# A change to a kernel

A Trainium2 kernel in raw Bass. Each change is traced through the code before it is run; then its result is given, and at the end why.

## The inputs

From the reference program:

~~~python
kernel_name = 'mk_lm_tower_d1_tok_ids256_r4_841f17'
~~~

The reference program's inputs, by name, type and shape:

~~~text
x: int32 [32, 128]
itok_BS_0_255: int32 [32, 128]
itok_BS_0_511: int32 [32, 128]
itok_BS_0_127: int32 [32, 128]
itok_BS_0_63: int32 [32, 128]
itok_BS_0_3: int32 [32, 128]
L0_tok_E_et: float32 [64, 16]
L0_tok_E_fc: float32 [64, 16]
L0_tok_E_sc: float32 [128, 16]
L0_tok_E_of: float32 [128, 16]
L0_tok_E_tt: float32 [64, 16]
L0_tok_E_rc: float32 [4, 16]
L0_tok_W: float32 [64, 96]
L0_tok_b: float32 [64]
L0_tok_gamma: float32 [64]
L0_tok_beta: float32 [64]
L0_attn_Q: float32 [8, 64, 64]
L0_attn_E: float32 [8, 64, 64]
L0_ffn_gamma: float32 [64]
L0_ffn_beta: float32 [64]
L0_ffn_Wr: float32 [64, 8]
L0_ffn_br: float32 [8]
L0_ffn_W1: float32 [8, 64, 128]
L0_ffn_b1: float32 [8, 128]
L0_ffn_W2: float32 [8, 128, 64]
L0_ffn_b2: float32 [8, 64]
~~~

## The kernel

This version passes the check below. Parts that the changes do not touch are left out, as marked.

~~~python
from contextlib import ExitStack
import concourse.bass as bass
from concourse import mybir
P = 128
ALU = mybir.AluOpType
ACT = mybir.ActivationFunctionType
AX = mybir.AxisListType
F32 = mybir.dt.float32
F16 = mybir.dt.float16
BF16 = mybir.dt.bfloat16
I32 = mybir.dt.int32
RMAX = bass.bass_isa.ReduceOp.max
class Steps:
    def __init__(self, eng, sem, base=0, per_iteration=None):
        self.eng, self.sem, self.base, self.n, self.per = eng, sem, base, 0, per_iteration
    def done(self, instruction):
        instruction.then_inc(self.sem, 1)
        self.n += 1
    def settle(self):
        self.eng.wait_ge(self.sem, self.base + self.n)
    def close(self):
        assert self.per is None or self.n == self.per, (self.n, self.per)
def lm_tower(nc, idx, tables, W, b, gamma, beta, Q, E, fgamma, fbeta, Wr, br, W1, b1, W2, b2, out):
    B, S = idx[0].shape
    N = B * S
    NT = N // P
    TG = 4
    NG = NT // TG
    GC = TG * P
    TR = 2 * TG
    D, KW = W.shape
    EMB = KW // len(tables)
    H = Q.shape[0]
    NX, _, FH = W1.shape
    HP = H // 2
    NC = 4
    EPS = 1e-5
    LIFT = (16.0, 1024.0, 1024.0)
# ... lines 39 to 41 left out
    with ExitStack() as ctx:
        def sb(name, shape, dt=F32):
            return ctx.enter_context(nc.sbuf_tensor(name, shape, dt))
        def sem(name):
            return ctx.enter_context(nc.semaphore(name))
        bank = [ctx.enter_context(nc.psum_tensor(f"bank{i}", [P, 512], F32)) for i in range(8)]
# ... lines 48 to 51 left out
        causal_q = sb("causal_q", [P, P])
        ones = sb("ones", [P, P])
        sel = sb("sel", [96, NC * P], BF16)
        row_i = sb("row_i", [P, NC], I32)
# ... lines 56 to 143 left out
        both = sb("both", [P, TR, NX])
# ... lines 145 to 177 left out
        q_done = sem("q_done"); qh_ready = sem("qh_ready"); q_used = sem("q_used")
# ... lines 179 to 191 left out
        N_WGT = 16 * 11
        ROUTE = 19
        OM_BANK = [0, 1, 2, 0, 1, 2, 0, 1]
        def q_bank(g, n):
            return bank[(3, 4, 7, 5)[n]] if isinstance(g, int) and g == 0 else bank[4]
        def a_bank(g, t):
            return bank[0] if isinstance(g, int) and g >= NG - 2 and t == 2 else bank[3]
        def tiles(g):
            return bass.ds(g * TG, TG)
        def wait(eng, s, value):
            if not isinstance(value, int) or value > 0:
                eng.wait_ge(s, value)
        @block.sync
        def _(sp):
            sp.wait_ge(emb_zero, 1)
            for n, (t, (c, r)) in enumerate(zip(tables, place)):
                v = t.shape[0]
                sp.dma_start(emb[r:r + v, c, n * EMB:(n + 1) * EMB], t).then_inc(s_emb, 16)
            for n, a in enumerate(idx):
                sp.dma_start(idx_i[n:n + 1, :], a.rearrange("(a b) s -> a (b s)", a=1)).then_inc(s_idx, 16)
            sp.dma_start(q_raw[0:D, :, :], Q.rearrange("h i j -> i h j")).then_inc(s_q, 16)
            sp.dma_start(q_raw[D:P, :, :], Q.rearrange("h i j -> i h j")).then_inc(s_q, 16)
            sp.dma_start(gam[:, :], gamma.rearrange("(a n) -> a n", a=1).broadcast_to([P, D])).then_inc(s_gam, 16)
            sp.dma_start(bet[:, :], beta.rearrange("(a n) -> a n", a=1).broadcast_to([P, D])).then_inc(s_gam, 16)
            sp.dma_start(e_raw[:, :, :], E.rearrange("h i j -> i h j")).then_inc(s_wgt, 16)
            for a in range(2):
                sp.dma_start(w1_raw[a * D:a * D + D, :, :], W1.rearrange("e d f -> d e f")).then_inc(s_wgt, 16)
                sp.dma_start(wr_raw[a * D:a * D + D, :], Wr).then_inc(s_wgt, 16)
                sp.dma_start(fg[a * D:a * D + D, :], fgamma.rearrange("(d a) -> d a", a=1)).then_inc(s_wgt, 16)
            sp.dma_start(fb[0:D, :], fbeta.rearrange("(d a) -> d a", a=1)).then_inc(s_wgt, 16)
            sp.dma_start(b1_raw[:, :], b1).then_inc(s_wgt, 16)
            sp.dma_start(br_raw[:, :], br.rearrange("(a n) -> a n", a=1)).then_inc(s_wgt, 16)
            sp.dma_start(w2[:, :, :], W2.rearrange("e f d -> f e d")).then_inc(s_wgt, 16)
            sp.wait_ge(b2_zero, 1)
            for k in (0, 8, 32, 40, 64, 72):
                sp.dma_start(b2_raw[k:k + NX, :], b2).then_inc(s_b2, 16)
            out_v = out.rearrange("(g t) p d -> p g t d", t=TG)
            res_v = res[:, :, :].rearrange("p (g t) d -> p g t d", t=TG)
            with sp.Fori(0, NG) as g:
                sp.wait_ge(res_ready, g + 1)
                sp.dma_start(out_v[:, bass.ds(g, 1), :, :].rearrange("p g t d -> p (g t) d"),
                             res_v[:, bass.ds(g, 1), :, :].rearrange("p g t d -> p (g t) d")).then_inc(s_out, 16)
            sp.wait_ge(s_out, 16 * NG)
        @block.gpsimd
        def _(pool):
            st = Steps(pool, pool_step)
            def link(ins):
                st.done(ins)
                st.settle()
            def select(a, pattern, base, slope, compare=ALU.not_equal, fill=1.0):
                link(pool.affine_select(out=a, in_=a, compare_op=compare, fill=fill, base=base, pattern=pattern,
                                        channel_multiplier=slope))
            pool.memset(emb[:, :, :], 0.0).then_inc(emb_zero, 1)
            link(pool.memset(ones[:, :], 1.0))
            pool.sem_inc(s_ones, 1)
            link(pool.memset(ident[:, :], 0.0))
# ... lines 248 to 264 left out
            def convert(k):
                x = slice(2 * k * GC, 2 * (k + 1) * GC)
                pool.tensor_copy(idx_b[0:6, x], idx_i[:, x]).then_inc(idx_more, 1)
# ... lines 268 to 282 left out
            def over(a, g):
                return a[:, g * TG:(g + 1) * TG].unsqueeze(2).broadcast_to([P, TG, D])
# ... lines 285 to 299 left out
                def f(k):
                    return hstats[:, g * TG:(g + 1) * TG, k]
# ... lines 302 to 319 left out
            def normal(g):
                pool.wait_ge(rstd_ready, g - 1)
                wait(pool, s_ready, g)
                pool.wait_ge(s32_ready, g)
                pool.tensor_tensor(sn[:, :, :], h[:, g * TG:(g + 1) * TG, :], over(mean, g), ALU.subtract).then_inc(sn_step, 1)
                pool.wait_ge(sn_step, g - 1)
                pool.tensor_tensor(sn[:, :, :], sn[:, :, :], over(rstd, g), ALU.mult).then_inc(sn_ready, 1)
            def keep(g, u):
                pool.wait_ge(sn_ready, g - 1)
                pool.wait_ge(a_done, (g - 1) * TG)
                pool.tensor_copy(s32[:, u, :, :], sn[:, :, :]).then_inc(s32_ready, 1)
# ... lines 331 to 350 left out
                def f(k):
                    return stats[:, x:y, k]
                def step(ins):
                    lc.done(ins)
                    lc.settle()
# ... lines 356 to 390 left out
        def _(dve):
            st = Steps(dve, dve_setup)
            def link(ins):
                st.done(ins)
                st.settle()
            def row(a):
                return a.rearrange("p a d -> p (a d)")
# ... lines 398 to 423 left out
            def one_hot(g, u):
                for c in range(NC):
                    if c == 0:
                        dve.wait_ge(spread, g * NC + 1)
                        src = bank[0][:, :]
                    else:
                        dve.wait_ge(copied, g * 3 + c)
                        src = idx_c[:, u, c, :]
                    dve.tensor_scalar(hot[:, u, c, :], src, row_id[:, c:c + 1], None, ALU.is_equal).then_inc(hot_ready, 1)
            def z_moments(g):
                dve.wait_ge(z_read, g + 2)
                for t in range(TG):
                    tt = bass.ds(g * TG + t, 1)
                    dve.bn_stats(row(stats[:, tt, :]), row(z[:, tt, :])).then_inc(z_stats, 1)
            def scales(x, y):
                link(dve.tensor_scalar(peak_all[:, x:y], peak_all[:, x:y], 1e-30, None, ALU.max))
                link(dve.tensor_scalar(pow2[:, x:y].bitcast(I32), peak_all[:, x:y].bitcast(I32), 0x7F800000, None,
                                       ALU.bitwise_and))
                link(dve.reciprocal(up[:, x:y], pow2[:, x:y]))
                for k in range(x, y):
                    dve.tensor_scalar(up[:, k:k + 1], up[:, k:k + 1], LIFT[k], None, ALU.mult).then_inc(scale_ready, 1)
                    st.done(dve.tensor_scalar(down[:, k:k + 1], pow2[:, k:k + 1], 1.0 / LIFT[k], None, ALU.mult))
                st.settle()
# ... lines 447 to 459 left out
                def f(k):
                    return stats[:, a:b, k]
# ... lines 462 to 472 left out
            def over(a, x, y):
                return a[:, x:y].unsqueeze(2).broadcast_to([P, y - x, D])
            def add_eps(x, y):
                dve.tensor_scalar(tmp[:, x:y], var[:, x:y], EPS, None, ALU.add).then_inc(batch_var, 1)
            def embed_scalars(x, y, root, n):
                dve.wait_ge(batch_sd, root)
                dve.reciprocal(rstd1[:, x:y], tmp2[:, x:y]).then_inc(ln1_ready, 1)
                dve.wait_ge(ln1_ready, n)
            def h_moments(g):
                wait(dve, h_ready, g)
                for t in range(TG):
                    tt = bass.ds(g * TG + t, 1)
                    dve.bn_stats(row(hstats[:, tt, :]), row(h[:, tt, :])).then_inc(h_stats, 1)
            def first_normal(g):
                x, y = g * TG, (g + 1) * TG
                ch.done(dve.tensor_tensor(s32[:, g, :, :], h[:, x:y, :], over(mean, x, y), ALU.subtract))
                ch.settle()
                dve.tensor_tensor(s32[:, g, :, :], s32[:, g, :, :], over(rstd, x, y), ALU.mult).then_inc(s32_ready, 1)
                dve.wait_ge(s32_ready, g + 1)
                twice = s32[:, g, :, :].unsqueeze(2).broadcast_to([P, TG, 2, D])
                wait(dve, t_done, g)
                ch.done(dve.tensor_copy(s16[:, :, 0:2, :], twice))
                ch.settle()
                dve.tensor_tensor(s16[:, :, 2:4, :], twice, s16[:, :, 0:2, :], ALU.subtract).then_inc(s_ready, 1)
            NA = (NG - 4) * TG
# ... lines 498 to 534 left out
            def mask(g, t):
                wait(dve, a_done, (g - 1) * TG + t + 1)
                dve.wait_ge(om_done, g * TG + t + 1)
                for n in (2 * t, 2 * t + 1):
                    dve.tensor_tensor(om8[:, n, :, :], bank[5 + OM_BANK[n]][:, :].rearrange("p (h t) -> p h t", t=P),
                                      causal_q[:, :].unsqueeze(1).broadcast_to([P, HP, P]), ALU.mult).then_inc(om_ready, 1)
            def back(g, src):
                dve.wait_ge(back_done, g + 1)
                dve.tensor_tensor(h[:, tiles(g), :], h[:, tiles(g), :],
                                  src.rearrange("p (t d) -> p t d", d=D), ALU.add).then_inc(back_ready, 1)
            def sum_stats(g):
                dve.wait_ge(back_ready, g + 1)
                for t in range(TG):
                    tt = bass.ds(g * TG + t, 1)
                    dve.bn_stats(row(stats[:, tt, :]), row(h[:, tt, :])).then_inc(h2_stats, 1)
            def deviation(g):
                dve.wait_ge(sd_ready, g - 1)
                dve.reciprocal(rstd[:, tiles(g)], sd[:, tiles(g)]).then_inc(rstd_ready, 1)
            def s_lower(g):
                dve.wait_ge(s_hi_ready, g - 1)
                dve.tensor_tensor(s16[:, :, 2:4, :], sn[:, :, :].unsqueeze(2).broadcast_to([P, TG, 2, D]),
                                  s16[:, :, 0:2, :], ALU.subtract).then_inc(s_ready, 1)
            def q_lower(g, u, n):
                dve.wait_ge(qh_ready, g * HP + n + 1)
                dve.tensor_tensor(ql[:, u, n, :], q_bank(g, n)[:, :], qh[:, u, n, :], ALU.subtract).then_inc(q_used, 1)
            def expert_input(g, u):
                dve.wait_ge(xn_ready, g + 1)
                dve.wait_ge(x_hi, g + 1)
                dve.tensor_tensor(x16[:, u, :, 1, :], z[:, tiles(g), :], x16[:, u, :, 0, :],
                                  ALU.subtract).then_inc(x_ready, 1)
# ... lines 565 to 567 left out
                def wide(a):
                    return a[:, :].unsqueeze(2).broadcast_to([P, TR, NX])
# ... lines 570 to 617 left out
            def attend(g, u, first=False):
                left = NG - 1 - g if isinstance(g, int) else NG
                mask(g, 0)
                if left == 0:
                    dve.wait_ge(w1_hi_ready, 2)
                    dve.scalar_tensor_tensor(out=w1_lo[:, :, :], in0=w1_raw[:, :, :], scalar=up[:, 1:2],
                                             in1=w1_hi[:, :, :], op0=ALU.mult, op1=ALU.subtract).then_inc(w1_ready, 1)
                    dve.scalar_tensor_tensor(out=wr_lo[:, :], in0=wr_raw[:, :], scalar=up[:, 2:3],
                                             in1=wr_hi[:, :], op0=ALU.mult, op1=ALU.subtract).then_inc(w1_ready, 1)
                if left >= 1:
                    q_lower(g + 1, 1 - u, 0)
                if left >= 2:
                    deviation(g + 2)
                mask(g, 1)
                if left >= 1:
                    q_lower(g + 1, 1 - u, 1)
                if left == 1:
                    dve.wait_ge(s_amax, 2)
                    scales(1, 3)
                if left == 0:
                    expert_input(0, 0)
                mask(g, 2)
                if left >= 1:
                    q_lower(g + 1, 1 - u, 2)
                if not first:
                    back(g - 1, bank[1][:, 256:512])
                if left == 0:
                    expert_input(1, 1)
                if left >= 2:
                    s_lower(g + 2)
                if left >= 3:
                    h_moments(g + 3)
                mask(g, 3)
                if left >= 1:
                    q_lower(g + 1, 1 - u, 3)
                if left and not first:
                    sum_stats(g - 1)
# ... lines 655 to 693 left out
            def finish(g):
                dve.wait_ge(fin_done, g + 1)
                dve.tensor_tensor(res[:, tiles(g), :], h[:, tiles(g), :],
                                  bank[7][:, 0:256].rearrange("p (t d) -> p t d", d=D), ALU.add).then_inc(res_ready, 1)
            def gated(g, e, first=False):
                dve.wait_ge(hid_ready, g * NX + e + 1)
                dve.wait_ge(w_done, g * NX + e + 1)
                if not first:
                    dve.wait_ge(y_part, (g - 1) * NX + e + 1)
                dve.tensor_tensor(hw[:, e, :], hid[:, e, :], bank[3 + e % 2][:, :], ALU.mult).then_inc(hw_ready, 1)
                if e == 4 and not first:
                    finish(g - 1)
            SLOTS = {5: (0, 2), 6: (2, 5), 7: (5, 7), 8: (7, 10), 9: (10, 12), 10: (12, 15), 11: (15, 17), 12: (17, 19)}
            def experts(p, first=False, more=True):
                for n in range(2 * NX):
                    if more and n < 2:
                        expert_input(p * 2 + 2 + n, n)
                    gated(p * 2 + n // NX, n % NX, first and n < NX)
                    if more and n in SLOTS:
                        for k in range(*SLOTS[n]):
                            route(p + 1, k, bank[2])
            experts(0, first=True)
            with dve.Fori(1, NG // 2 - 1) as p:
                experts(p)
            experts(NG // 2 - 1, more=False)
            finish(NG - 1)
        @block.scalar
        def _(act):
            act.dma_start(w_raw[:, :], W).then_inc(s_w, 16)
            act.dma_start(wT[KW:KW + 1, :], b.rearrange("(a n) -> a n", a=1)).then_inc(s_emb, 16)
            act.wait_ge(s_ones, 1)
            act.activation(tmp2[:, 0:1], ones[:, 0:1], ACT.Sqrt)
            for c in range(NC):
                act.wait_ge(pe_embT, c + 1)
                act.activation(embT[:, c, :], bank[1 + c][0:KW + 1, 0:P],
                               ACT.Copy).then_inc(embT_ready if c < NC - 1 else zT_read, 1)
            act.wait_ge(s_idx, 96)
            act.wait_ge(idx_zero, 1)
            for g in range(2):
                act.activation(idx_b[0:6, g * GC:(g + 1) * GC], idx_i[:, g * GC:(g + 1) * GC],
                               ACT.Copy).then_inc(idx_ready, 1)
            def copies(g, u, first=False):
                for c in range(1, NC):
                    if not first:
                        act.wait_ge(hot_ready, (g - 2) * NC + c + 1)
                    act.wait_ge(spread, g * NC + c + 1)
                    act.activation(idx_c[:, u, c, :], bank[c][:, :], ACT.Copy).then_inc(copied, 1)
            def zT_copy(g, u):
                act.wait_ge(zt_done, g + 1)
                act.activation(zT[:, u, :], bank[4 + u][:, :], ACT.Copy).then_inc(zT_read, 1)
            def z_copy(g):
                act.wait_ge(z_done, g + 1)
                act.activation(z[:, tiles(g), :], bank[6][:, 0:TG * D].rearrange("p (t d) -> p t d", d=D),
                               ACT.Copy).then_inc(z_read, 1)
            copies(0, 0, True)
            copies(1, 1, True)
            act.wait_ge(scale_ready, 1)
            act.activation(q_hi[:, :], q_raw[:, :, :].rearrange("p h j -> p (h j)"), ACT.Copy,
                           scale=up[:, 0:1]).then_inc(q_hi_ready, 1)
            with act.Fori(1, NG // 2 - 1) as i:
                for u in range(2):
                    zT_copy(i * 2 + u - 2, u)
                    copies(i * 2 + u, u)
                    z_copy(i * 2 + u - 2)
            def root(n, x, y):
                act.wait_ge(batch_var, n)
                act.activation(tmp2[:, x:y], tmp[:, x:y], ACT.Sqrt).then_inc(batch_sd, 1)
            NA = (NG - 4) * TG
            zT_copy(NG - 4, 0)
            copies(NG - 2, 0)
            z_copy(NG - 4)
            zT_copy(NG - 3, 1)
            root(1, 0, NA)
            copies(NG - 1, 1)
            z_copy(NG - 3)
            zT_copy(NG - 2, 0)
            z_copy(NG - 2)
            zT_copy(NG - 1, 1)
            root(2, 0, 2 * TG)
            def deviation(g):
                act.wait_ge(var_ready, g - 1)
                act.activation(sd[:, tiles(g)], var[:, tiles(g)], ACT.Sqrt).then_inc(sd_ready, 1)
            def sT_copy(g, u):
                act.wait_ge(t_done, g + 1)
                wait(act, q_done, (g - 1) * HP)
                act.activation(sTm[:, u, :], bank[0][:, 0:256].bitcast(F16), ACT.Copy).then_inc(sTm_ready, 1)
                wait(act, om_done, (g - 1) * TG)
                act.activation(sTh[:, u, :], bank[0][:, 256:512].bitcast(F16), ACT.Copy).then_inc(sT_ready, 1)
                act.activation(sTl[:, u, :], bank[1][:, 0:256].bitcast(F16), ACT.Copy).then_inc(sT_ready, 1)
            def s_upper(g):
                act.wait_ge(sn_ready, g - 1)
                act.wait_ge(t_done, g)
                act.activation(s16[:, :, 0:2, :], sn[:, :, :].unsqueeze(2).broadcast_to([P, TG, 2, D]),
                               ACT.Copy).then_inc(s_hi_ready, 1)
            def q_upper(g, u, n):
                act.wait_ge(q_done, g * HP + n + 1)
                wait(act, om_done, (g - 1) * TG)
                act.activation(qh[:, u, n, :], q_bank(g, n)[:, :], ACT.Copy).then_inc(qh_ready, 1)
            def a_copy(g, t):
                act.wait_ge(a_done, g * TG + t + 1)
                wait(act, r_done, g)
                act.activation(aT[:, :, t * P:(t + 1) * P], a_bank(g, t)[:, :].rearrange("p (a t) -> p a t", t=P),
                               ACT.Copy).then_inc(a_ready, 1)
            def r_copy(g):
                act.wait_ge(r_done, g + 1)
                act.activation(rT[:, :], bank[2][:, :], ACT.Copy).then_inc(bank2_read, 1)
            def attend(g, u, first=False):
                left = NG - 1 - g if isinstance(g, int) else NG
                if left >= 1:
                    q_upper(g + 1, 1 - u, 0)
                if left >= 2:
                    deviation(g + 2)
                if not first:
                    r_copy(g - 1)
                if left >= 1:
                    q_upper(g + 1, 1 - u, 1)
                if left == 0:
                    x_upper(0, 0)
                    x_upper(1, 1)
                a_copy(g, 0)
                if left >= 2:
                    s_upper(g + 2)
                if left >= 1:
                    q_upper(g + 1, 1 - u, 2)
                a_copy(g, 1)
                if left >= 1:
                    q_upper(g + 1, 1 - u, 3)
                if left == 0:
                    xT_copy(0, bank[4])
                a_copy(g, 2)
                if left == 0:
                    xT_copy(1, bank[4])
                if left >= 2:
                    sT_copy(g + 2, u)
                a_copy(g, 3)
            sT_copy(0, 0)
            z_copy(NG - 1)
            for n in range(HP):
                q_upper(0, 0, n)
            sT_copy(1, 1)
            attend(0, 0, first=True)
            root(3, NA, NT)
            act.wait_ge(pe_bias, 1)
            act.activation(w1_raw[:, :, :], w1_raw[:, :, :], ACT.Copy, scale=fg[:, 0:1]).then_inc(w1_scaled, 1)
            act.activation(wr_raw[:, :], wr_raw[:, :], ACT.Copy, scale=fg[:, 0:1]).then_inc(w1_scaled, 1)
            with act.Fori(0, (NG - 4) // 2) as i:
                for u in (1, 0):
                    attend(i * 2 + (1 if u else 2), u)
            attend(NG - 3, 1)
            attend(NG - 2, 0)
            act.wait_ge(batch_sd, 3)
            act.activation(tmp2[:, 0:1], ones[:, 0:1], ACT.Gelu)
            act.wait_ge(scale_ready, 3)
            act.activation(wr_hi[:, :], wr_raw[:, :], ACT.Copy, scale=up[:, 2:3]).then_inc(w1_hi_ready, 1)
            act.activation(w1_hi[:, :, :], w1_raw[:, :, :], ACT.Copy, scale=up[:, 1:2]).then_inc(w1_hi_ready, 1)
            def x_upper(g, u):
                act.wait_ge(xn_ready, g + 1)
                wait(act, xt_done, g - 1)
                act.activation(x16[:, u, :, 0, :], z[:, tiles(g), :], ACT.Copy).then_inc(x_hi, 1)
            def xT_copy(g, src):
                act.wait_ge(xt_done, g + 1)
                act.activation(xT[:, bass.ds(g * GC, GC)], src[:, 0:256].bitcast(F16), ACT.Copy).then_inc(xT_ready, 1)
            def tanh_gap(p):
                act.wait_ge(dve_gate, p * ROUTE + 9)
                act.activation(tanh[:, :], gap[:, :], ACT.Tanh, scale=0.5).then_inc(tanh_ready, 1)
            attend(NG - 1, 1)
            def gelu(g, e, first=False):
                act.wait_ge(hid_done, g * NX + e + 1)
                if not first:
                    act.wait_ge(hw_ready, (g - 1) * NX + e + 1)
                act.activation(hid[:, e, :], bank[e % 2][:, :], ACT.Gelu, bias=b1_f[:, e:e + 1],
                               scale=down[:, 1:2]).then_inc(hid_ready, 1)
            def gT_copy(g, u):
                act.wait_ge(gt_done, g + 1)
                wait(act, w_done, (g - 1) * NX)
                act.activation(gT[:, u, :], bank[7][0:96, 256:512].bitcast(F16), ACT.Copy).then_inc(gT_ready, 1)
            def yT_copy(g, u):
                act.wait_ge(y_part, (g + 1) * NX)
                wait(act, fin_done, g)
                act.activation(yT[:, :], bank[5 + u][:, :], ACT.Copy).then_inc(yT_ready, 1)
            def experts(p, first=False, more=True):
                for n in range(2 * NX):
                    u, e = n // NX, n % NX
                    g = p * 2 + u
                    start = first and u == 0
                    if start and e == 0:
                        x_upper(2, 0)
                        gelu(0, 0, True)
                        r_copy(NG - 1)
                        tanh_gap(0)
                        continue
                    if more and n in ((4, 6) if start else (2, 4)):
                        xT_copy(g + 2 + (n == (6 if start else 4)), bank[2])
                    if more and n == NX + 2:
                        tanh_gap(p + 1)
                    if more and n < 2:
                        x_upper(p * 2 + 2 + n, n)
                    gelu(g, e, start)
                    if start and e == 2:
                        gT_copy(0, 0)
                    if e == 1 and not start:
                        yT_copy(g - 1, 1 - u)
                    if n == (7 if start else 6) or (more and n == 2 * NX - 2):
                        gT_copy(g + 1, 1 - u)
            experts(0, first=True)
            with act.Fori(1, NG // 2 - 1) as p:
                experts(p)
            experts(NG // 2 - 1, more=False)
            yT_copy(NG - 1, 1)
        @block.tensor
        def _(pe):
            def stay_warm(n):
                for _ in range(n):
                    pe.matmul(bank[7][:, 0:P], ones[:, :], ones[:, :], start=True, stop=True)
            pe.wait_ge(w_sum, 1)
            pe.wait_ge(s_ones, 1)
            pe.matmul(bank[0][:, 0:1], ones[0:D, :], w_abs[:, :], start=True, stop=True).then_inc(pe_wabs, 1)
            stay_warm(0)
            pe.wait_ge(s_id, 1)
            pe.wait_ge(s_emb, 16 * 7)
            pe.wait_ge(one_ready, 1)
            for c in range(NC):
                pe.transpose(bank[1 + c][0:KW + 1, 0:P], emb[:, c, :], ident[:, :]).then_inc(pe_embT, 1)
            pe.wait_ge(w_ready, 1)
            pe.transpose(bank[5][0:KW, 0:D], w_pos[:, :], ident[0:D, 0:D]).then_inc(pe_embT, 1)
            stay_warm(0)
            pe.wait_ge(embT_ready, 4)
            pe.wait_ge(zT_read, 1)
            for c in range(NC):
                mm = pe.matmul(bank[6][:, c * D:(c + 1) * D], embT[:, c, :], wT[:, :], start=True, stop=True)
            mm.then_inc(pe_tab, 1)
            def spread_idx(g, first=False):
                for c in range(NC):
                    if not first:
                        if c == 0:
                            pe.wait_ge(hot_ready, (g - 1) * NC + 1)
                        else:
                            pe.wait_ge(copied, (g - 1) * 3 + c)
                    pe.matmul(bank[c][:, :], sel[:, c * P:(c + 1) * P],
                              idx_b[:, g * GC:(g + 1) * GC] if isinstance(g, int) else idx_b[:, bass.ds(g * GC, GC)],
                              start=True, stop=True).then_inc(spread, 1)
            def look_up(g, u):
                pe.wait_ge(hot_ready, (g + 1) * NC)
                wait(pe, zT_read, g)
                for c in range(NC):
                    pe.matmul(bank[4 + u][:, :], tab[:, c, 0:2, :].rearrange("p k d -> p (k d)"), hot[:, u, c, :],
                              start=(c == 0), stop=False)
                for c in range(NC):
                    o = c % 2 * D
                    mm = pe.matmul(bank[4 + u][o:o + D, :], tab[:, c, 2, :], hot[:, u, c, :],
                                   start=False, stop=(c >= NC - 2))
                mm.then_inc(zt_done, 1)
            def fold_z(g, u):
                pe.wait_ge(zT_read, g + 2)
                pe.wait_ge(z_read, g + 1)
                for t in range(TG):
                    mm = pe.matmul(bank[6][:, t * D:(t + 1) * D], zT[:, u, t * P:(t + 1) * P], fold[:, :],
                                   start=True, stop=True)
                mm.then_inc(z_done, 1)
            pe.wait_ge(idx_ready, 1)
            pe.wait_ge(s_sel, 1)
            spread_idx(0, True)
            stay_warm(0)
            pe.wait_ge(idx_ready, 2)
            spread_idx(1)
            pe.wait_ge(tab_ready, 1)
            look_up(0, 0)
            pe.wait_ge(fold_ready, 1)
            with pe.Fori(1, NG // 2 - 1) as i:
                pe.wait_ge(idx_more, i)
                for u in range(2):
                    spread_idx(i * 2 + u)
                    fold_z(i * 2 + u - 2, u)
                    look_up(i * 2 + u - 1, 1 - u)
            pe.wait_ge(idx_more, NG // 2 - 1)
            spread_idx(NG - 2)
            fold_z(NG - 4, 0)
            look_up(NG - 3, 1)
            spread_idx(NG - 1)
            fold_z(NG - 3, 1)
            look_up(NG - 2, 0)
            fold_z(NG - 2, 0)
            look_up(NG - 1, 1)
            def turn(g):
                pe.wait_ge(s_ready, g + 1)
                wait(pe, back_ready, g - 2)
                wait(pe, sT_ready, 2 * g)
                for dst, k in ((bank[0][:, 0:256], 1), (bank[0][:, 256:512], 0), (bank[1][:, 0:256], 2)):
                    for t in range(TG):
                        mm = pe.transpose(dst[:, t * 64:(t + 1) * 64].bitcast(F16),
                                          s16[:, t, k:k + 2, :].rearrange("p k d -> p (k d)"), ident16[:, :])
                mm.then_inc(t_done, 1)
            def project(g, u, n):
                pe.wait_ge(sTm_ready, g + 1)
                wait(pe, q_used, g * HP + n if not isinstance(g, int) or g > 0 else 0)
                for k, w in enumerate((q_hi, q_lo)):
                    mm = pe.matmul(q_bank(g, n)[:, :], w[:, n * P:(n + 1) * P], sTm[:, u, :],
                                   start=(k == 0), stop=(k == 1))
                mm.then_inc(q_done, 1)
            def omega(g, u, t):
                wait(pe, om_ready, g * 2 * TG + [0, 1, 3, 5][t])
                if t == 0:
                    pe.wait_ge(sT_ready, 2 * (g + 1))
                    pe.wait_ge(q_used, (g + 1) * HP)
                tt = slice(t * P, (t + 1) * P)
                for k, (sx, qx) in enumerate(((sTh, qh), (sTh, ql), (sTl, qh))):
                    for par in range(2):
                        r = slice(par * D, par * D + D)
                        mm = pe.matmul(bank[5 + OM_BANK[2 * t + par]][:, :], sx[r, u, tt], qx[r, u, :, tt],
                                       start=(k == 0), stop=(k == 2))
                mm.then_inc(om_done, 1)
            def weigh(g, u, t):
                if t == 0:
                    pe.wait_ge(s32_ready, g + 1)
                free = t - 1 if isinstance(g, int) and g >= NG - 2 and t >= 2 else t
                wait(pe, a_ready, g * TG + free)
                pe.wait_ge(om_ready, (g * TG + t + 1) * 2)
                for par in range(2):
                    mm = pe.matmul(a_bank(g, t)[par * D:par * D + D, :], s32[:, u, t, :],
                                   om8[:, 2 * t + par, :, :].rearrange("p a t -> p (a t)"), start=True, stop=True)
                mm.then_inc(a_done, 1)
            def mix(g):
                pe.wait_ge(a_ready, (g + 1) * TG)
                pe.wait_ge(bank2_read, g + 1)
                for n in range(HP):
                    o = n % 2 * D
                    mm = pe.matmul(bank[2][o:o + D, :], eT[:, n, :], aT[:, n, :], start=(n < 2), stop=(n >= 2))
                mm.then_inc(r_done, 1)
            def back(g, dst):
                pe.wait_ge(bank2_read, g + 2)
                for t in range(TG):
                    mm = pe.matmul(dst[:, t * D:(t + 1) * D], rT[:, t * P:(t + 1) * P], fold[:, :],
                                   start=True, stop=True)
                mm.then_inc(back_done, 1)
            def turn_x(g, u, dst):
                pe.wait_ge(x_ready, g + 1)
                wait(pe, xT_ready, g)
                for t in range(TG):
                    mm = pe.transpose(dst[:, t * 64:(t + 1) * 64].bitcast(F16),
                                      x16[:, u, t, :, :].rearrange("p k d -> p (k d)"), ident16[:, :])
                mm.then_inc(xt_done, 1)
            def logits(g, u, p, dst):
                pe.wait_ge(xT_ready, g + 1)
                wait(pe, dve_gate, p * ROUTE - (ROUTE - 1))
                for t in range(TG):
                    o = dst[:, 256 + (u * TG + t) * NX:256 + (u * TG + t + 1) * NX]
                    x = xT[:, bass.ds(g * GC + t * P, P)]
                    pe.matmul(o, x, wr_hi[:, :], start=True, stop=False)
                    mm = pe.matmul(o, x, wr_lo[:, :], start=False, stop=True)
                mm.then_inc(lg_done, 1)
            def hidden(g, e):
                wait(pe, hid_ready, g * NX + e - 1)
                rhs = xT[:, g * GC:(g + 1) * GC] if isinstance(g, int) else xT[:, bass.ds(g * GC, GC)]
                for k, w in enumerate((w1_hi, w1_lo)):
                    mm = pe.matmul(bank[e % 2][:, :], w[:, e, :], rhs, start=(k == 0), stop=(k == 1))
                mm.then_inc(hid_done, 1)
            def attend(g, u, first=False):
                left = NG - 1 - g if isinstance(g, int) else NG
                omega(g, u, 0)
                if left >= 1:
                    project(g + 1, 1 - u, 0)
                if not first:
                    mix(g - 1)
                omega(g, u, 1)
                if left >= 1:
                    project(g + 1, 1 - u, 1)
                weigh(g, u, 0)
                if not first:
                    back(g - 1, bank[1][:, 256:512])
                omega(g, u, 2)
                if left >= 1:
                    project(g + 1, 1 - u, 2)
                weigh(g, u, 1)
                if left == 0:
                    turn_x(0, 0, bank[4])
                omega(g, u, 3)
                if left >= 1:
                    project(g + 1, 1 - u, 3)
                if left == 0:
                    pe.wait_ge(w1_ready, 2)
                    logits(0, 0, 0, bank[4])
                weigh(g, u, 2)
                if left >= 2:
                    turn(g + 2)
                if left == 0:
                    turn_x(1, 1, bank[4])
                weigh(g, u, 3)
                if left == 0:
                    logits(1, 1, 0, bank[4])
                    hidden(0, 0)
            def fold_beta():
                pe.wait_ge(s_wgt, N_WGT)
                pe.wait_ge(beta_ready, 1)
                pe.transpose(bank[2][:, 0:NX], b1_raw[:, :], ident[0:NX, 0:NX])
                for e in range(NX):
                    pe.matmul(bank[2][:, NX + e:NX + e + 1], w1_raw[0:D, e, :], fb[0:D, 0:1], start=True, stop=True)
                pe.matmul(bank[2][:, 2 * NX:3 * NX], beta_row[:, :], wr_raw[0:D, :], start=True, stop=False)
                pe.matmul(bank[2][:, 2 * NX:3 * NX], ones[0:1, :], br_raw[:, :], start=False, stop=True)
                for n in range(HP):
                    mm = pe.transpose(bank[2][:, 256 + n * D:256 + (n + 1) * D],
                                      e_raw[:, 2 * n:2 * n + 2, :].rearrange("p h d -> p (h d)"), ident[0:D, 0:D])
                mm.then_inc(pe_bias, 1)
            fold_beta()
            stay_warm(4)
            turn(0)
            pe.wait_ge(q_ready, 1)
            fold_z(NG - 1, 1)
            for n in range(HP):
                project(0, 0, n)
            turn(1)
            pe.wait_ge(z_read, NG + 1)
            attend(0, 0, first=True)
            with pe.Fori(0, (NG - 4) // 2) as i:
                for u in (1, 0):
                    attend(i * 2 + (1 if u else 2), u)
            for g in range(NG - 3, NG):
                attend(g, g % 2)
            mix(NG - 1)
            pe.wait_ge(back_ready, NG - 1)
            hidden(0, 1)
            back(NG - 1, bank[6][:, 0:256])
            def turn_gate(g, p):
                pe.wait_ge(dve_gate, (p + 1) * ROUTE)
                wait(pe, res_ready, g - 1)
                for t in range(TG):
                    src = gate16[:, bass.ds(g * TG + t, 1), :, :, :].rearrange("p a x y e -> p (a x y e)")
                    mm = pe.transpose(bank[7][0:96, 256 + t * 64:256 + (t + 1) * 64].bitcast(F16), src, ident16[:, :])
                mm.then_inc(gt_done, 1)
            def spread_gate(g, u, e):
                if e == 0:
                    pe.wait_ge(gT_ready, g + 1)
                wait(pe, hw_ready, g * NX + e - 1)
                pe.matmul(bank[3 + e % 2][:, :], sel_w[:, e, :], gT[:, u, :], start=True, stop=True).then_inc(w_done, 1)
            def outer(g, u, e):
                pe.wait_ge(hw_ready, g * NX + e + 1)
                o = e % 2 * D
                if e == 0:
                    wait(pe, yT_ready, g - 1)
                    pe.matmul(bank[5 + u][0:D, :], b2_p[:, :], gT[:, u, :], start=True, stop=False)
                mm = pe.matmul(bank[5 + u][o:o + D, :], w2[:, e, :], hw[:, e, :], start=(e == 1), stop=(e >= NX - 2))
                mm.then_inc(y_part, 1)
            def finish(g):
                pe.wait_ge(yT_ready, g + 1)
                for t in range(TG):
                    mm = pe.matmul(bank[7][:, t * D:(t + 1) * D], yT[:, t * P:(t + 1) * P], fold[:, :],
                                   start=True, stop=True)
                mm.then_inc(fin_done, 1)
            def experts(p, first=False, more=True):
                if first:
                    hidden(0, 2)
                    turn_gate(0, 0)
                    hidden(0, 3)
                for n in range(2 * NX):
                    u, e = n // NX, n % NX
                    g = p * 2 + u
                    start = first and u == 0
                    if not start:
                        hidden(g, e)
                    elif 2 <= e < NX - 2:
                        hidden(g, e + 2)
                    spread_gate(g, u, e)
                    if e >= 2:
                        outer(g, u, e - 2)
                    elif not start:
                        outer(g - 1, 1 - u, NX - 2 + e)
                    if more and n in (1, 3):
                        turn_x(g + 2 + n // 2, n // 2, bank[2])
                    if more and n in (2, 4):
                        logits(g + 1 + n // 2, n // 2 - 1, p + 1, bank[2])
                    if e == 4 and not start:
                        finish(g - 1)
                    if n == 6:
                        turn_gate(g + 1, p)
                    if more and n == 2 * NX - 2:
                        turn_gate(g + 1, p + 1)
            pe.wait_ge(b2_ready, 3)
            pe.wait_ge(gate_zero, 1)
            experts(0, first=True)
            with pe.Fori(1, NG // 2 - 1) as p:
                experts(p)
            experts(NG // 2 - 1, more=False)
            outer(NG - 1, 1, NX - 2)
            outer(NG - 1, 1, NX - 1)
            finish(NG - 1)
_INS = ['x', 'itok_BS_0_255', 'itok_BS_0_511', 'itok_BS_0_127', 'itok_BS_0_63', 'itok_BS_0_3',
        'L0_tok_E_et', 'L0_tok_E_fc', 'L0_tok_E_sc', 'L0_tok_E_of', 'L0_tok_E_tt', 'L0_tok_E_rc',
        'L0_tok_W', 'L0_tok_b', 'L0_tok_gamma', 'L0_tok_beta', 'L0_attn_Q', 'L0_attn_E',
        'L0_ffn_gamma', 'L0_ffn_beta', 'L0_ffn_Wr', 'L0_ffn_br', 'L0_ffn_W1', 'L0_ffn_b1', 'L0_ffn_W2', 'L0_ffn_b2']
def kernel(**inputs):
    import numpy as _np
    import concourse.bacc as _bacc
    from concourse import mybir as _mybir
    from concourse.bass_utils import run_bass_kernel_spmd as _run
    nc = _bacc.Bacc("TRN2", target_bir_lowering=False, num_devices=1)
    arrays, args = {}, []
    for name in _INS:
        a = _np.ascontiguousarray(inputs[name])
        arrays[f"in_{name}_dram"] = a
        args.append(nc.dram_tensor(f"in_{name}_dram", a.shape, _mybir.dt.from_np(a.dtype), kind="ExternalInput").ap())
    B, S = inputs['x'].shape
    D = inputs['L0_tok_W'].shape[0]
    out = nc.dram_tensor("out_dram", (B, S, D), _mybir.dt.float32, kind="ExternalOutput").ap()
    lm_tower(nc, args[0:6], args[6:12], *args[12:], out)
    r = _run(nc, [arrays], core_ids=[0])
    return r.results[0]["out_dram"]
~~~

## The check

Each version is built for the chip and then run in the instruction-level simulator with its race detector on. The run must end, and the outputs must be finite and agree with the reference within bounds. A version can fail by a data race, a semaphore race, a deadlock, NaN or inf, wrong values, a read of memory that it has not written, or a refusal by the build. The simulator fills memory that was never written with NaN and refuses most reads of bytes that still belong to an earlier tile. The race detector takes semaphore waits and drains, with what follows from them, as order. Queue order serves between TensorE's matmuls and transposes, except in the row-tile case below; on another engine it does not order a compute instruction's write after an earlier compute instruction's read, whatever the distance. It also counts as data races, when nothing orders them, two engines on one PSUM bank and 32-partition quadrant, reads included; two matmuls from different row tiles of one tiling mode into one bank and quadrant; and two Pool instructions in which different Q7 cores both read or both write the same 16 partitions, the cores being counted from each operand's start partition. A wait on an engine's compute instruction covers its earlier compute instructions. Most reads of SBUF or PSUM bytes last written under another tensor's name are refused, padding included.

## Change 1, to the kernel above

~~~diff
--- before.py
+++ after.py
@@ -1093,14 +1093,16 @@
                     mm = pe.transpose(bank[2][:, 256 + n * D:256 + (n + 1) * D],
                                       e_raw[:, 2 * n:2 * n + 2, :].rearrange("p h d -> p (h d)"), ident[0:D, 0:D])
                 mm.then_inc(pe_bias, 1)
+            stay_warm(4)
             fold_beta()
-            stay_warm(4)
+            stay_warm(0)
             turn(0)
             pe.wait_ge(q_ready, 1)
             fold_z(NG - 1, 1)
             for n in range(HP):
                 project(0, 0, n)
             turn(1)
+            stay_warm(6)
             pe.wait_ge(z_read, NG + 1)
             attend(0, 0, first=True)
             with pe.Fori(0, (NG - 4) // 2) as i:
~~~

### Trace

1. The hunk makes three edits, all in `block.tensor`.
   - (a) `stay_warm(4)` now stands before `fold_beta()`. It is four matmuls of `ones` by `ones` into `bank[7][:, 0:P]`.
   - (b) The `stay_warm(4)` after `fold_beta()` becomes `stay_warm(0)`, which emits nothing.
   - (c) A new `stay_warm(6)` sits between `turn(1)` and `pe.wait_ge(z_read, NG + 1)`. It is six more matmuls into `bank[7][:, 0:P]`.
   - No semaphore, shape or tag changes.

2. Operands of (a): `ones` is [P, P] F32, written by Pool's `memset`. That write is followed by `st.settle()` and `pool.sem_inc(s_ones, 1)`. PE passes `pe.wait_ge(s_ones, 1)` at its start, so the read is covered. The output is 128 fp32 columns, 512 bytes, inside one 2 KiB bank, with `start=True, stop=True`.

3. Does (a) meet another user of bank 7? The matmuls no longer follow the `s_wgt` and `beta_ready` waits inside `fold_beta`. PE's instructions before that point write banks 0 to 3 (`spread_idx`), 4 and 5 (`look_up`), 6 (`fold_z`) and 1 to 6 in setup. None leaves a result in bank 7 for a reader. ACT's printed reads up to there are banks 1 to 4, then 4, 5 and 6. The first result produced in bank 7 is `project(0, 0, 2)`, later on PE. Edit (a) closes on that.

4. Edit (b) removes four matmuls that carried no increment, so no wait loses its count. `turn(0)` still has its own `pe.wait_ge(s_ready, g + 1)`. Nothing consumes the old warm output.

5. Edit (c), facts. `q_bank` returns `bank[(3, 4, 7, 5)[n]]` for g = 0, so n = 0, 1, 2, 3 go to banks 3, 4, 7 and 5. `project(0, 0, 2)` therefore writes all 512 columns of bank 7 and increments `q_done` to 3. Its two readers are:
   - ACT, `q_upper(0, 0, 2)`: `act.wait_ge(q_done, 3)`, then it copies `q_bank(0, 2)[:, :]` to `qh` and raises `qh_ready` to 3.
   - DVE, `q_lower(0, 0, 2)`: `dve.wait_ge(qh_ready, 3)`, then it subtracts from the same bank and raises `q_used` to 3.

   PE goes on to `project(0, 0, 3)`, `turn(1)` and then the six warm matmuls, which overwrite columns 0 to 127 of bank 7.

6. Is there a wait on PE between `project(0, 0, 2)` and the warm matmuls that implies those reads are over?
   - `project(0, 0, 3)` waits `sTm_ready >= 1`. Its `q_used` wait is given 0 and is dropped.
   - `turn(1)` waits `s_ready >= 2`. `back_ready` at -1 is dropped. It also waits `sT_ready >= 2`.
   - `sT_ready` reaches 2 in `sT_copy(0, 0)`. ACT issues that before `z_copy(NG - 1)` and the four `q_upper(0, 0, n)`, so it says nothing about them.
   - `z_read >= NG + 1` comes after the warm matmuls. Even if earlier, `z_copy(NG - 1)` precedes `q_upper` on ACT.

7. That leaves `s_ready >= 2`. Its second increment is the last instruction of DVE's `first_normal(1)`, which itself waits only `t_done >= 1`, given by `turn(0)`. It would cover `q_lower(0, 0, 2)` only if DVE issued that before `first_normal(1)`. The call sequence lies in left-out lines. Nothing in `first_normal(1)` needs `q_used` or `qh_ready`: it needs `h`, `mean`, `rstd` and a free `s16`, free as soon as `turn(0)` is done. The printed waits thus give no order to the bank 7 reads.

8. Where does the code itself release bank 7? In `omega(g, u, 0)`: `pe.wait_ge(q_used, (g + 1) * HP)`, with value 4 for g = 0. This precedes the first `omega` writes to bank 5 and, at t = 1 with `OM_BANK[2]` = 2, bank 7. The new matmuls stand ahead of that wait, in `attend(0, 0, first=True)`.

9. Consequence: the write can meet ACT's or DVE's read. The Trainium skill's PSUM page says two engines on one bank and quadrant at once collide, without arbitration, and readers mostly get wrong data. Should the warm write land before the read, columns 0 to 127 of Q for head pair 2 would be 128.0, a sum of 128 ones. So values are also at risk. Later PE users of bank 7 are safe by queue order.

10. Weighing: (a) and (b) close. Edit (c) overwrites `project(0, 0, 2)`'s result in bank 7 before the `q_used` wait that frees it. The one possible cover is an unseen DVE order. No wait cycle or build refusal arises. Forecast: a data race on bank 7 between the six warm matmuls on PE and the reads in `q_upper(0, 0, 2)` and `q_lower(0, 0, 2)`, reported ahead of any wrong values.

Verdict before the run: it fails with a data race (chance of passing: 10 in 100).

### Result

The version failed with a data race.

~~~text
PsumBankConflict: PSUM bank conflict (core 0): Activation READ(bank7) and the earlier PE WRITE(bank7) both use PSUM bank 7, partitions 0-31, and nothing orders them: the earlier instruction is PE instruction #192 and engine Activation is only synchronized with PE instructions through #175.
Prior Instruction I-2922 :  PE Matmult out=[dt.float32@bank7_set:[[512, 128], [1, 128]]] in=[dt.float32@ones_set:[[128, 128], [1, 128]], dt.float32@ones_set:[[128, 128], [1, 128]]] start_tensor_calc=True stop_tensor_calc=True tile_size=(128, 128) tile_position=(0, 0) 
Current Instruction I-2072 : ACT Activation wait:S[q_done]>=3 out=[dt.float16@qh_set+1024:[[4096, 128], [1, 512]]] in=[dt.float32@bank7_set:[[512, 128], [1, 512]], 0, 1, 0] func=ActivationFunctionType.Copy  update:S[qh_ready]++1
~~~

## Trying a fix

Step 8 found this fault: the warm write, PE instruction #192, precedes any wait that frees bank 7, while `q_upper(0, 0, 2)`, waiting `q_done` >= 3, knows PE only through #175. The fill needs a free bank. Bank 6 is free once `z_read` reaches NG + 1.

~~~diff
--- before.py
+++ after.py
@@ -903,7 +903,7 @@
         @block.tensor
         def _(pe):
-            def stay_warm(n):
+            def stay_warm(n, dst=bank[7]):
                 for _ in range(n):
-                    pe.matmul(bank[7][:, 0:P], ones[:, :], ones[:, :], start=True, stop=True)
+                    pe.matmul(dst[:, 0:P], ones[:, :], ones[:, :], start=True, stop=True)
             pe.wait_ge(w_sum, 1)
             pe.wait_ge(s_ones, 1)
@@ -1103,6 +1103,6 @@
                 project(0, 0, n)
             turn(1)
-            stay_warm(6)
             pe.wait_ge(z_read, NG + 1)
+            stay_warm(6, bank[6])
             attend(0, 0, first=True)
             with pe.Fori(0, (NG - 4) // 2) as i:
~~~

`z_copy(NG - 1)` is the last reader of bank 6, and `omega(0, 0, 0)` already relies on the same `z_read` wait to overwrite that bank with `start=True`. The six matmuls hold all four Q banks intact and add no increment or new wait, so no count changes and no deadlock arises. The remaining risk is a left-out reader of bank 6, or of bank 7 near edit (a), which is unlikely. Chance of passing: 94 in 100.

The patched version passed the check.

The pass confirms that the three edited places together clear the reported race and bring no other failure in this check; it was not run on a chip. This cures the fault. It gives up the fill before the `z_read` wait. The forecast's "is the last reader of bank 6" holds only up to `attend`: `mask` reads that bank again. Its "left-out reader" doubt is settled for this check. No other printed place needs mending.

## Why change 1 failed

Two engines must not use one PSUM bank and 32-partition quadrant unordered, and PE's queue order binds no other engine. The Trainium skill's PSUM page says such a collision is not arbitrated and readers mostly get wrong data, so wrong values are possible on a chip (not run). Edit (c) put writes to bank 7 behind `project(0, 0, 2)`, with no PE wait between them that covers the read in `q_upper(0, 0, 2)`. Before the change, the nearest `stay_warm(4)` stood ahead of `project(0, 0, 2)` on PE's queue.

The trace in hindsight. The forecast was right, with the true cause. Steps 5 to 8 decided it: the accesses to bank 7, the waits of `turn(1)`, and the late `q_used` wait.

Step 3 has a slip: "1 to 6 in setup" leaves out `bank[0][:, 0:1]`, written by the `w_abs` matmul, so setup covers banks 0 to 6. Bank 7 stays untouched and the step's conclusion holds.

Step 7's "waits only `t_done >= 1`" passes over `ch.settle()` and `dve.wait_ge(s32_ready, g + 1)` in `first_normal`. These wait for DVE's own steps, so the argument stands. The step left one doubt, the DVE call order in left-out lines. The result settles it for ACT's read: had `s_ready >= 2` implied `q_lower(0, 0, 2)`, it would also have implied the third `qh_ready` increment, and so that read. The DVE read is likely exposed too, but the message does not name it. Step 9's wrong values were not reported.

The patched version passed with the fill in bank 6, behind the `z_read` wait, which agrees with this cause.

To carry over. When filler matmuls are moved along PE's queue, check which other engine may still use the bank and quadrant they write at the new place, and find the PE wait before them that covers each such use.
